# Thinning of semaphore waits in the pair pipeline: per-pair degree slots, column staging waits, window and pre-activation waits, and the order of ACT work in a step

A Trainium2 kernel in raw Bass, reviewed for correctness before it was run.

## The reference

~~~python
import numpy as np
import jax
import jax.numpy as jnp
def _softmax(x, axis=-1):
    return jax.nn.softmax(x, axis=axis)
def _gelu(x):
    return jax.nn.gelu(x, approximate=True)
def _silu(x):
    return jax.nn.silu(x)
def _sigmoid(x):
    return jax.nn.sigmoid(x)
def _layernorm(x, axis=-1, eps=1e-05):
    m = jnp.mean(x, axis=axis, keepdims=True)
    v = jnp.var(x, axis=axis, keepdims=True)
    return (x - m) / jnp.sqrt(v + eps)
def _scatter_add(tgt, idx, src, axis=0):
    return tgt.at[idx].add(src)
def _segment_sum(src, seg, n):
    return jax.ops.segment_sum(src, seg, n)
kernel_name = 'mk_gnn_resnorm_d1_gnn_r8_6c7342'
def setup_inputs(seed: int=0):
    np.random.seed(seed)
    _w = jnp.asarray
    def _rec_inputs():
        import jax
        import jax.numpy as jnp
        _gk = jax.random.key(seed)
        x = -0.0005121 + 1.001 * jax.random.normal(jax.random.fold_in(_gk, 1), (12500, 64), jnp.float32)
        _s = jax.random.randint(jax.random.fold_in(_gk, 2), (100000,), 0, 12500, jnp.int32)
        _d = jax.random.randint(jax.random.fold_in(_gk, 3), (100000,), 0, 12500, jnp.int32)
        _loop = jnp.arange(12500, dtype=jnp.int32)
        src = jnp.concatenate([_s, _d, _loop])
        dst = jnp.concatenate([_d, _s, _loop])
        _o = jnp.argsort(dst, stable=True)
        src = src[_o]
        dst = dst[_o]
        edge_attr_32 = 0.000216709 + 1.00012 * jax.random.normal(jax.random.fold_in(_gk, 12), (212500, 32), jnp.float32)
        return (x, src, dst, edge_attr_32)
    x, src, dst, edge_attr_32 = _rec_inputs()
    def _L0_gnn_setup():
        import jax, jax.numpy as jnp
        import numpy as np
        N_NODES = 6250
        N_EDGES = 100000
        D_NODE = 64
        D_EDGE = 32
        D_HID = 128
        def _mlp(x, W1, b1, W2, b2):
            return jax.nn.relu(x @ W1 + b1) @ W2 + b2
        key = jax.random.key(seed)
        ks = jax.random.split(key, 12)
        inp = {'nodes': jax.random.normal(ks[0], (N_NODES, D_NODE), dtype=jnp.float32), 'row': jax.random.randint(ks[1], (N_EDGES,), 0, N_NODES, dtype=jnp.int32), 'col': jax.random.randint(ks[2], (N_EDGES,), 0, N_NODES, dtype=jnp.int32), 'edge_features': jax.random.normal(ks[3], (N_EDGES, D_EDGE), dtype=jnp.float32)}
        d_in_msg = 2 * D_NODE + D_EDGE
        inp['mW1'] = jax.random.normal(ks[4], (d_in_msg, D_HID), dtype=jnp.float32) / np.sqrt(d_in_msg)
        inp['mb1'] = jnp.zeros((D_HID,), dtype=jnp.float32)
        inp['mW2'] = jax.random.normal(ks[5], (D_HID, D_NODE), dtype=jnp.float32) / np.sqrt(D_HID)
        inp['mb2'] = jnp.zeros((D_NODE,), dtype=jnp.float32)
        d_in_upd = 2 * D_NODE
        inp['uW1'] = jax.random.normal(ks[6], (d_in_upd, D_HID), dtype=jnp.float32) / np.sqrt(d_in_upd)
        inp['ub1'] = jnp.zeros((D_HID,), dtype=jnp.float32)
        inp['uW2'] = jax.random.normal(ks[7], (D_HID, D_NODE), dtype=jnp.float32) / np.sqrt(D_HID)
        inp['ub2'] = jnp.zeros((D_NODE,), dtype=jnp.float32)
        return inp
    _L0_gnn_all = _L0_gnn_setup()
    _L0_gnn_in = {k: v for k, v in _L0_gnn_all.items() if k in ('mW1', 'mb1', 'mW2', 'mb2', 'uW1', 'ub1', 'uW2', 'ub2')}
    del _L0_gnn_all
    return {'x': x, 'src': src, 'dst': dst, 'edge_attr_32': edge_attr_32, 'L0_gnn_mW1': _L0_gnn_in['mW1'], 'L0_gnn_mb1': _L0_gnn_in['mb1'], 'L0_gnn_mW2': _L0_gnn_in['mW2'], 'L0_gnn_mb2': _L0_gnn_in['mb2'], 'L0_gnn_uW1': _L0_gnn_in['uW1'], 'L0_gnn_ub1': _L0_gnn_in['ub1'], 'L0_gnn_uW2': _L0_gnn_in['uW2'], 'L0_gnn_ub2': _L0_gnn_in['ub2']}
def reference(x, src, dst, edge_attr_32, L0_gnn_mW1, L0_gnn_mb1, L0_gnn_mW2, L0_gnn_mb2, L0_gnn_uW1, L0_gnn_ub1, L0_gnn_uW2, L0_gnn_ub2):
    import jax
    import jax.numpy as jnp
    def _L0_gnn_ref(nodes, row, col, edge_features, mW1, mb1, mW2, mb2, uW1, ub1, uW2, ub2):
        import jax, jax.numpy as jnp
        import numpy as np
        N_NODES = 6250
        N_EDGES = 100000
        D_NODE = 64
        D_EDGE = 32
        D_HID = 128
        def _mlp(x, W1, b1, W2, b2):
            return jax.nn.relu(x @ W1 + b1) @ W2 + b2
        msg_in = jnp.concatenate([nodes[row], nodes[col], edge_features], axis=-1)
        messages = _mlp(msg_in, mW1, mb1, mW2, mb2)
        aggregated = jax.ops.segment_sum(messages, col, num_segments=nodes.shape[0])
        upd_in = jnp.concatenate([nodes, aggregated], axis=-1)
        return _mlp(upd_in, uW1, ub1, uW2, ub2)
    x = _layernorm(x + _L0_gnn_ref(x, src, dst, edge_attr_32, L0_gnn_mW1, L0_gnn_mb1, L0_gnn_mW2, L0_gnn_mb2, L0_gnn_uW1, L0_gnn_ub1, L0_gnn_uW2, L0_gnn_ub2), axis=-1)
    return x
_drawn_inputs = setup_inputs
def setup_inputs(seed=0):
    import zlib
    import numpy as np
    out = dict(_drawn_inputs(seed))
    spreads = {'L0_gnn_mb1': (0.0, 0.1),
     'L0_gnn_mb2': (0.0, 0.1),
     'L0_gnn_ub1': (0.0, 0.437),
     'L0_gnn_ub2': (0.0, 0.358)}
    factors = {}
    for name, (base, spread) in spreads.items():
        noise = np.random.default_rng([zlib.crc32(name.encode()), seed]).standard_normal(out[name].shape)
        drawn = base * np.exp(spread * noise) if base else spread * noise
        out[name] = jnp.asarray(drawn.astype(out[name].dtype))
    for name, factor in factors.items():
        out[name] = (out[name] * factor).astype(out[name].dtype)
    return out
~~~

## The kernel before

This version passed the check below.

Parts that the change does not touch are left out, as marked.

~~~python
from contextlib import ExitStack
from itertools import count as count_up
import concourse.bass as bass
from concourse import mybir
F32 = mybir.dt.float32
I32 = mybir.dt.int32
U8 = mybir.dt.uint8
ALU = mybir.AluOpType
ACT = mybir.ActivationFunctionType
AX_X = mybir.AxisListType.X
P = 128
N, E = 12500, 212500
D, DE, H = 64, 32, 128
EPS = 1e-5
TILES = 4
GE = TILES * P
PT = 2 * TILES
PW = PT * P
NG = -(-E // GE)
PAIRS = -(-E // PW)
SLOTS = 4
ITERS = PAIRS // SLOTS
LAST_PAIR = PAIRS - 1
LAST_COUNT = E - LAST_PAIR * PW
TAIL = LAST_COUNT - GE
ET = -(-E // P)
WIN = P - DE
WMAX = N - WIN
NC = 256
NP = NC // 2
CHUNKS = N // NC
LAST = (N - CHUNKS * NC) // 2
LAG = 6
ENDS = CHUNKS + 1 - (ITERS - LAG)
TURN = 8
RING = TURN * NC
DEG = 96
BLOCKS = CHUNKS + 1
PLACE_MAX = N - 1 + CHUNKS * NC
XZ = (BLOCKS - 1) * 2 * NC + 2 * NC + N - CHUNKS * NC
HIGH = (1 << 14) - NC
NEAR_END = PAIRS - 3
XC = PT * P
XN = N // XC
XLAST = (N - XN * XC) // 4
XL = 2
TABLE = [(q, P if q < XN else XLAST) for q in range(XN + 1)]
RAW = 6
FIRST = RAW + 1
PREP = 3
TWOS = 10
DFIRST = 6 * SLOTS
SI, SR = LAST_PAIR // 3, 3
ZEROS_ACT = (1, 3)
ZEROS_DVE = (0, 2, 4, 5, 6)
Q_FITS = 7
Q_WEIGHTS = 8
Q_DST = 4
Q_PAIRS = 8
X_AFTER = {0: 3, 1: 4, 3: 5, 5: 6}
ONES = 100
UPD, Y, SQUARES, SCALE, STORE, PUT = 0, 1, 2, 3, 4, 5
STAGES = ((UPD,), (Y,), (SQUARES,), (SCALE, PUT))
EARLY = 16
COL_FROM = 11
COL_EVERY = 2
COL_TILE = PT - 1
COL_ACT = 60
COL_LOADS = (12, 16, 12, 12, 8)
COL_DVE = 32
COL_GROUP = 6
DVE_FROM = COL_ACT
assert sum(COL_LOADS) == COL_ACT and all(n % 4 == 0 for n in COL_LOADS)
WORD = 4
COL_MADE = 6
BASE = 16512 + NC * WORD
TAB = (PAIRS + 2) // 2
LAST_ROWS = TILES - 1
LAST_TILES = ((LAST_ROWS, P), (TILES, TAIL))
GR = H + 1
SUM_ROWS = -(-(N + P) // P) * P
# ... lines 82 to 87 left out
def gnn_kernel(nc, x, xT, srcT, dst, dstT, edgeT, mW1, mb1, mW2T, mb2, uW1, ub1, uW2, ub2, out):
    table_src = nc.dram_tensor("table_src", (N, H), F32, kind="Internal").ap()
    table_dst = nc.dram_tensor("table_dst", (N, H), F32, kind="Internal").ap()
    sums_d = nc.dram_tensor("sums_d", (SUM_ROWS, GR), F32, kind="Internal").ap()
    with ExitStack() as ctx:
        def sb(name, shape, dt=F32):
            return ctx.enter_context(nc.sbuf_tensor(name, shape, dt))
        def pb(name, shape):
            return ctx.enter_context(nc.psum_tensor(name, shape, F32))
        def sem(name):
            return ctx.enter_context(nc.semaphore(name))
# ... lines 99 to 103 left out
        start_b = sb("start_b", [P, PAIRS])
        both_i = sb("both_i", [DE + 1, PAIRS], I32)
        start_i = both_i[0:1, :]
        ring_i = both_i[DE:DE + 1, :]
        idx_all = sb("idx_all", [P, PAIRS * PT], I32)
        raw_x = sb("raw_x", [P, RAW - SLOTS, PT, D])
        gath = sb("gath", [P, SLOTS, PW])
        onehot = sb("onehot", [P, SLOTS, PT * WIN])
        lhs = sb("lhs", [P, SLOTS, PW])
        rhs = sb("rhs", [P, SLOTS, H])
        xwin = sb("xwin", [D + 1, SLOTS, WIN])
        hid = sb("hid", [P, SLOTS, PW])
        deg = sb("deg", [P, SLOTS])
        place = sb("place", [P, PAIRS])
        lane = sb("lane", [P, 1])
        col_f = sb("col_f", [P, 2 * TAB])
        col_tab = sb("col_tab", [P, 2, P], I32)
        col_x = sb("col_x", [D, SLOTS, P])
        root = sb("root", [P, 1])
        ident = sb("ident", [P, P])
        iota = sb("iota", [P, WIN])
        ones = sb("ones", [P, P])
        w_src = sb("w_src", [P, H])
        w_dst = sb("w_dst", [D + 1, H])
        mw2t = sb("mw2t", [D, H])
# ... lines 129 to 268 left out
        block = ctx.enter_context(nc.Block())
        def after(eng, s, value):
            if not isinstance(value, int) or value > 0:
                eng.wait_ge(s, value)
        def let(eng):
            eng.sem_inc(passed, 1)
        def cols(start, count):
            return slice(start, start + count) if isinstance(start, int) else bass.ds(start, count)
        def spot(n):
            return n + n // NC * NC + NC
        def chunk(c, count):
            return cols(c * 2 * NC + NC, count)
        def sums_of(c, count):
            return cols(c * 2 * NC, count)
        def pair(it, k, back=0):
            it, k = it + (k - back) // SLOTS, (k - back) % SLOTS
            p = it * SLOTS + k
            return None if isinstance(p, int) and not 0 <= p < PAIRS else (p, it, k)
        def is_last(p):
            return isinstance(p, int) and p == LAST_PAIR
        def hot(k, j, m):
            return onehot[0:m, k, j * WIN:(j + 1) * WIN]
        def win(p, k):
            at = 2 * P + (p // 2 * P if isinstance(p, int) and p < PREP else 0)
            return ps_sum[(k + 1) % 2][0:WIN, at:at + P]
        def parts(p):
            return ((0, TILES, P), (TILES, 1, TAIL)) if is_last(p) else ((0, PT, P),)
        def tiles_of(p):
            return [(first + j, m) for first, t, m in parts(p) for j in range(t)]
        def rows_of(p):
            return LAST_ROWS if is_last(p) else PT
        def count_of(p):
            return LAST_COUNT if is_last(p) else PW
        def steps_for_pre(p):
            return 0 if isinstance(p, int) and p < 0 else p + 2 if is_raw(p) else p
        def steps_for_sum(p):
            return 0 if isinstance(p, int) and p < 0 else p + 3
        def steps_for_window(p):
# ... lines 307 to 342 left out
        def raw(r, j):
            return hid[:, r, j * D:(j + 1) * D] if r < SLOTS else raw_x[:, r - SLOTS, j, :]
        def has_cols(p):
            return COL_FROM <= p < PAIRS and (p - COL_FROM) % COL_EVERY == 0
        def col_tile(p):
# ... lines 348 to 352 left out
        def col_batches(p):
            return sum(has_cols(q) for q in range(COL_FROM, p + 1))
        def col_before(p):
            return next((q for q in range(p - SLOTS, COL_FROM - 1, -SLOTS) if has_cols(q)), None)
        def first_cols(p):
# ... lines 358 to 391 left out
            for n in range(0, len(regs), COL_GROUP):
                of = [two_columns(nc.vector, *regs[n + j:n + j + 2]) for j in range(0, len(regs[n:n + COL_GROUP]), 2)]
                for two in of:
                    for col in two:
                        nc.vector.lower_ap(col)
                for j, (first, second) in enumerate(of):
                    at = start + n + 2 * j
                    ins = nc.vector.tensor_tensor(to[:, at:at + 2].bitcast(I32), first, second, ALU.bitwise_or)
            return ins
        def wait_cols(eng, p):
            if p == COL_FROM:
                eng.wait_ge(cols_tabled, 6)
            if col_before(p) is not None:
                eng.wait_ge(pe_steps, steps_for_pre(col_before(p)))
            let(eng)
        def src_by_tile(p, j, m):
            return bass.IndirectOffsetOnAxis(ap=idx_all[0:m, p * PT + j:p * PT + j + 1], axis=0)
        HALVES = (slice(0, DFIRST * PT), slice(DFIRST * PT, NG * TILES))
        def free(c, slot):
            return c - slot if isinstance(c, int) else c
        def all_nodes(eng, node, looped=True):
            for c in range(1 if looped else CHUNKS):
                for k in range(UPD, STORE + 1):
                    node(c, k, NP)
            if looped:
                with eng.Fori(1, CHUNKS) as c:
                    for k in range(UPD, STORE + 1):
# ... lines 419 to 454 left out
        def _(sp):
# ... lines 456 to 458 left out
            def load_pair(p, it, k):
# ... lines 460 to 462 left out
                here = dst[cols(p * PW, count)].rearrange("(a n) -> a n", a=1)
                sp.dma_start(dst_t[0:WIN, k, 0:count], here.broadcast_to([WIN, count])).then_inc(dst_b_in[k], 16)
            def load_two(p, it, k):
                count = count_of(p) + count_of(p + 1)
                sp.wait_ge(pe_steps, steps_for_pre(p + 1 - SLOTS))
                to = lhs[WIN:P, k:k + 2, :].rearrange("p s n -> p (s n)")[:, 0:count]
                sp.dma_start(to, edgeT[:, cols(p * PW, count)]).then_inc(edge_two_in[k // 2], 16)
                here = dst[cols(p * PW, count)].rearrange("(a n) -> a n", a=1)
                to = dst_t[0:WIN, k:k + 2, :].rearrange("p s n -> p (s n)")[:, 0:count]
                sp.dma_start(to, here.broadcast_to([WIN, count])).then_inc(dst_two_in[k // 2], 16)
            win_regs = []
            def load_window(p, it, k):
                if isinstance(p, int) and SLOTS <= p < SLOTS + PREP:
                    sp.wait_ge(first_wins, 1)
                elif not (isinstance(p, int) and p < SLOTS):
                    sp.wait_ge(pe_steps, steps_for_window(p - SLOTS))
                if p < SLOTS:
                    start = sp.value_load(start_i[0:1, cols(p, 1)], min_val=0, max_val=WMAX)
# ... lines 481 to 534 left out
            with sp.Else():
                for p in range(PREP):
                    sp.wait_ge(edge_in[p], 16)
                    sp.wait_ge(dst_b_in[p], 16)
                    sp.wait_ge(win_in[p], 16)
                sp.wait_ge(win_in[PREP], 16)
                sp.wait_ge(idx_rest_in, 16)
                sp.wait_ge(onehot_made, 2)
                sp.wait_ge(lhs_made, 2)
                sp.dma_start(mb1b, mb1.broadcast_to([P, H])).then_inc(mb1_in, 16)
                sp.wait_ge(g_zero, 1)
                sp.dma_start(sums_d.rearrange("(r p) g -> p r g", p=P),
                             g_new.rearrange("p (a g) -> p a g", a=1).broadcast_to([P, SUM_ROWS // P, GR])).then_inc(g_cleared, 16)
                def load(t, m):
                    if isinstance(t, int) and t == 0:
# ... lines 550 to 565 left out
        def _(pool):
# ... lines 567 to 586 left out
            for r in range(RAW):
                if r > 0:
                    pool.wait_ge(raw_got[r - 1], 16 * PT)
                for j in range(PT):
                    pool.indirect_dma_start(raw(r, j), None, x, src_by_tile(r, j, P)).then_inc(raw_got[r], 16)
            pool.wait_ge(fits_ready, 1)
            fit = pool.value_load(fits[0:1, 0:1], min_val=0, max_val=1)
            stored(pool, 0)
            def step(it, k):
# ... lines 596 to 601 left out
                for n, (j, m) in enumerate(tiles):
                    if n == 1 and p + 1 == EARLY:
                        pool.wait_ge(idx_last_in, 16)
                    if n == len(tiles) - 1 and RAW + SLOTS <= p + 1 < PAIRS:
                        pool.wait_ge(hsum_made, p + 1 - SLOTS + 1)
                    pool.indirect_dma_start(gath[0:m, k, j * H:(j + 1) * H], None, table_src, src_by_tile(p, j, m)).then_inc(gathered[k], 16)
            with pool.If(fit == 1):
                pool.wait_ge(idx_rest_in, 16)
                pairs(pool, step, lambda *chunk: None, lambda i: None)
            with pool.Else():
                stored(pool, 1)
                pool.wait_ge(lhs_made, 2)
                for p in range(PREP):
                    pool.wait_ge(edge_in[p], 16)
# ... lines 616 to 623 left out
                def tile(t, m):
                    pool.wait_ge(g_isrc_in, t * 16 + 16)
                    pool.wait_ge(g_idst_in, t * 16 + 16)
                    after(pool, g_put, t * 16)
                    let(pool)
                    for got, table, ix, done in ((g_src, table_src, g_isrc, g_src_got), (g_dst, table_dst, g_idst, g_dst_got),
                                                 (g_old, sums_d, g_idst, g_old_got)):
                        pool.indirect_dma_start(got[0:m, :], None, table,
                                                bass.IndirectOffsetOnAxis(ap=ix[0:m, :], axis=0)).then_inc(done, 16)
                    pool.wait_ge(g_done, t + 1)
                    let(pool)
                    pool.indirect_dma_start(sums_d, bass.IndirectOffsetOnAxis(ap=g_iout[0:m, :], axis=0),
                                            g_new[0:m, :], None).then_inc(g_put, 16)
                tiles(pool, tile)
        @block.tensor
        def _(pe):
            pe.wait_ge(weights_in, 16)
            def window(p, it, k):
                pe.wait_ge(win_in[k], it * 16 + 16)
                pe.wait_ge(edge_w_in, 16)
                if not (isinstance(p, int) and p < PREP):
                    pe.wait_ge(rhs_made, p - 1)
                return nc.tensor.matmul(win(p, k), xwin[:, k, :], w_dst[:, :], start=True, stop=True)
            def turn_raw(p):
                pe.wait_ge(raw_got[p], 16 * PT)
                after(pe, hid_made, p - 1)
                for j in range(PT):
                    mm = nc.tensor.transpose(ps_pre[p % 2][0:D, j * P:(j + 1) * P], raw(p, j), ident[:, :])
                mm.then_inc(raw_turned, 1)
            zeroed = {i: (xdeg_zero_act, n + 1) for n, i in enumerate(ZEROS_ACT)}
            zeroed |= {i: (xdeg_zero_dve, n + 2) for n, i in enumerate(ZEROS_DVE)}
            def make_rows(phase, q, m):
                kk, w = ((P, w_src), (D, w_dst))[phase]
                pe.wait_ge(x_in[q // XL], 16)
                pe.wait_ge(*zeroed[q // XL])
                after(pe, rows_out[phase], q - 1)
                for j in range(PT if m == P else 4):
# ... lines 661 to 664 left out
            for q, m in TABLE:
                make_rows(0, q, m)
                if q == Q_FITS:
# ... lines 668 to 670 left out
                    nc.tensor.matmul(ps_sum[0][0:1, PAIRS:PAIRS + 1], bad_x[:, :], ones[0:1, 0:1], start=False, stop=True)
                    nc.tensor.matmul(ps_sum[0][:, 0:SI * SR], ones[0:SI, :], spread[:, :, :].rearrange("p i k -> p (i k)"),
                                     start=True, stop=True)
                    nc.tensor.matmul(ps_sum[0][:, SI * SR:PAIRS], ones[0:1, :], low_x[:, :],
                                     start=True, stop=True).then_inc(bad_summed, 1)
                if q == Q_WEIGHTS:
                    pe.wait_ge(node_w_in, 16 * 7)
                    nc.tensor.matmul(ps_node[:, 0:H], mw2t[:, :], uw1b[:, :], start=True, stop=True)
                    nc.tensor.matmul(ps_node[0:DEG + 1, H:2 * H], mb2c[:, :], uw1b[:, :], start=True, stop=True).then_inc(node_w, 1)
            pe.wait_ge(fits_ready, 1)
            fit = pe.value_load(fits[0:1, 0:1], min_val=0, max_val=1)
            def pre(p, it, k):
                to = ps_pre[k % 2]
                pe.wait_ge(lhs_made, p + 1)
                edges_here(pe, p, it, k)
                pe.wait_ge(rhs_made, p + 1)
                if is_raw(p):
                    pe.wait_ge(raw_copied, p + 1)
                    pe.wait_ge(raw_zero, 1)
                    for j in range(PT):
                        nc.tensor.matmul(to[:, j * H:(j + 1) * H], lhs[:, k, j * P:(j + 1) * P], rhs[:, k, :], start=True, stop=False)
                        mm = nc.tensor.matmul(to[:, j * H:(j + 1) * H], raw_t[:, j * P:(j + 1) * P], w_src[:, :], start=False, stop=True)
                    mm.then_inc(raw_pre, 1)
                    return
                pe.wait_ge(hsum_made, p - 1)
                for j, m in tiles_of(p):
                    by_cols = has_cols(p) and (j == col_tile(p) or j == TILES and is_last(p))
                    mm = nc.tensor.matmul(to[0:m, j * H:(j + 1) * H], lhs[:, k, j * P:j * P + m], rhs[:, k, :], start=True,
                                          stop=not by_cols)
                    if by_cols:
                        if j == col_tile(p):
                            pe.wait_ge(cols_act, col_batches(p) + is_last(p))
                            pe.wait_ge(cols_dve, 2 * col_batches(p))
                        of = col_x[:, k if j == col_tile(p) else PAIRS % SLOTS, 0:m]
                        mm = nc.tensor.matmul(to[0:m, j * H:(j + 1) * H], of, w_src[0:D, :], start=False, stop=True)
                return mm
            def summing(p, it, k):
                bank = ps_sum[k % 2]
                pe.wait_ge(hid_made, p + 1)
                if is_last(p):
                    pe.wait_ge(last_made, len(LAST_TILES))
                pe.wait_ge(onehot_made, p + 1)
                after(pe, added, 2 * (p - 1))
                pe.wait_ge(rhs_made, min(p + SLOTS, PAIRS) if isinstance(p, int) else p + SLOTS)
                for j, m in tiles_of(p):
                    nc.tensor.matmul(bank[:, 0:WIN], hid[0:m, k, j * H:(j + 1) * H], hot(k, j, m),
                                     start=(j == 0), stop=(m == TAIL or j == PT - 1))
                return nc.tensor.matmul(bank[:, P:P + WIN], deg[0:WIN, k:k + 1].broadcast_to([WIN, P]), ident[0:WIN, 0:WIN],
                                        start=True, stop=True)
            def step(it, k):
                before = pair(it, k, 1)
                if it * SLOTS + k == COL_MADE + 1:
                    pe.wait_ge(cols_listed, 2)
                    for half in range(2):
                        ins = nc.tensor.transpose(ps_node[0:TAB, half * P:(half + 1) * P], col_f[:, half * TAB:(half + 1) * TAB], ident[:, :])
                    ins.then_inc(cols_turned, 1)
                if before and is_raw(before[0]) and before[0] > 0:
                    turn_raw(before[0])
                if pair(it, k, 2):
                    done = summing(*pair(it, k, 2))
                if before and is_raw(before[0]):
                    pre(*before)
                if pair(it, k, -1) and not is_raw(pair(it, k, -1)[0]):
                    done = pre(*pair(it, k, -1))
                if pair(it, k, -PREP):
                    done = window(*pair(it, k, -PREP))
                done.then_inc(pe_steps, 1)
            def tail(i):
                if i in (0, 2):
                    summing(*pair(ITERS, 0, 2 - i // 2)).then_inc(pe_steps, 1)
            def node(c, k, m, i=0, general=False):
                bank = ps_ends[i]
                if k == UPD:
# ... lines 744 to 761 left out
                    nc.tensor.matmul(bank[:, 0:2 * m], w_x[DEG:DEG + 1, :], degs, start=False, stop=False)
                    nc.tensor.matmul(bank[:, 0:2 * m], w_x[0:D, :], xz[0:D, at], start=False, stop=True).then_inc(upd_pre, 1)
                if k == Y:
                    if c == 0:
# ... lines 766 to 782 left out
            with pe.Else():
# ... lines 784 to 787 left out
                def tile(t, m):
                    pe.wait_ge(g_e_in, t * 16 + 16)
                    pe.wait_ge(g_col, t + 1)
                    nc.tensor.matmul(ps_pre[0][0:m, 0:H], g_e[:, 0:m], g_w, start=True, stop=True)
                    nc.tensor.transpose(ps_turn[0][0:m, 0:m], g_col_b[0:m, 0:m], ident[0:m, 0:m]).then_inc(g_mm, 1)
                    pe.wait_ge(g_ready, t + 1)
                    nc.tensor.matmul(ps_sum[0][0:m, 0:GR], g_same[0:m, 0:m], g_h[0:m, :], start=True, stop=True).then_inc(g_comb, 1)
                tiles(pe, tile)
                def part(b, m):
                    pe.wait_ge(g_back, b * 16 + 16)
                    after(pe, g_copied, 2 * b)
                    nc.tensor.transpose(ps_turn[0][:, 0:m], g_old[0:m, 0:H], ident[0:m, 0:m])
                    nc.tensor.transpose(ps_turn[1][0:DEG + 1, 0:m], g_old[0:m, GR - DEG - 1:GR], ident[0:m, 0:m]).then_inc(g_turn, 1)
                blocks(pe, part)
                all_nodes(pe, lambda c, k, m: node(c, k, m, 0, True), looped=False)
        @block.scalar
        def _(act):
# ... lines 805 to 820 left out
            def copy_raw(p):
                act.wait_ge(raw_turned, p + 1)
                after(act, raw_pre, p)
                nc.scalar.copy(raw_t[0:D, :], ps_pre[p % 2][0:D, :]).then_inc(raw_copied, 1)
            def copy_window(p, it, k):
                act.wait_ge(first_wins, 1) if isinstance(p, int) and p < PREP else act.wait_ge(pe_steps, steps_for_window(p))
                after(act, added, 2 * (p - SLOTS))
                nc.scalar.copy(rhs[0:WIN, k, :], win(p, k)).then_inc(rhs_made, 1)
# ... lines 829 to 847 left out
            def relu_raw(p):
                after(act, pe_steps, steps_for_sum(p - SLOTS))
                act.wait_ge(raw_pre, p + 1)
                nc.scalar.activation(hid[:, p % SLOTS, :], ps_pre[p % 2][:, :], ACT.Relu).then_inc(hid_made, 1)
                act.wait_ge(hid_made, p + 1)
                act.sem_inc(hsum_made, 1)
            def relu(p, it, k):
                act.wait_ge(hsum_made, p + 1)
                h = hid[:, k, 0:rows_of(p) * H]
                nc.scalar.activation(h, h, ACT.Relu).then_inc(hid_made, 1)
            def relu_last(p, it, k):
                act.wait_ge(pe_steps, steps_for_pre(p))
                for j, m in LAST_TILES:
                    at = slice(j * H, (j + 1) * H)
                    nc.scalar.activation(hid[0:m, k, at], ps_pre[k % 2][0:m, at], ACT.Relu).then_inc(last_made, 1)
            def step(it, k):
                before = pair(it, k, 1)
                if before and is_raw(before[0]):
                    if before[0] > 0:
                        copy_raw(before[0])
                    relu_raw(before[0])
                elif before:
                    relu(*before)
                p = it * SLOTS + k
                to = (k + 2) % SLOTS
                if has_cols(p + 2):
                    if p + 2 == COL_FROM:
                        first_regs(p + 2)
                    held = act_regs.pop() + load_regs(act, p + 2, COL_LOADS[0], COL_LOADS[1])
                    copy_batch(act, nc.scalar.copy, to, 0, held)
                    start = len(held)
                    for count in COL_LOADS[2:]:
                        done = copy_batch(act, nc.scalar.copy, to, start, load_regs(act, p + 2, start, count))
                        start += count
                    done.then_inc(cols_act, 1)
                if p + 2 >= COL_FROM and has_cols(p + 3):
                    first_regs(p + 3)
                if p + 2 == LAST_PAIR:
                    act.wait_ge(pe_steps, steps_for_pre(PAIRS - SLOTS))
                    let(act)
                    held = load_regs(act, PAIRS, 0, TAIL)
                    copy_batch(act, nc.scalar.copy, PAIRS % SLOTS, 0, held).then_inc(cols_act, 1)
                if pair(it, k, 1 - PREP) and pair(it, k, 1 - PREP)[0] >= PREP:
                    copy_window(*pair(it, k, 1 - PREP))
            def tail(i):
                if i == 0:
                    relu_last(*pair(ITERS, 0, 1))
                if i == 1:
                    relu(*pair(ITERS, 0, 1))
            def node(c, k, m, i=0):
                if k == UPD:
                    act.wait_ge(upd_pre, c + 1)
                    after(act, y_pre, free(c, i))
                    nc.scalar.activation(upd[:, i, 0:2 * m], ps_ends[i][:, 0:2 * m], ACT.Relu, bias=ub1c[:, 0:1]).then_inc(upd_made, 1)
                if k == SQUARES:
                    act.wait_ge(y_pre, c + 1)
                    after(act, yout_made, free(c, i))
                    for j in range(2):
                        nc.scalar.activation(sq[0:m, i, j, :], ps_ends[i][0:m, 2 * P + j * D:2 * P + (j + 1) * D], ACT.Square,
                                             accum_out=stat[0:m, i, 2, j:j + 1]).then_inc(var_made, 1)
                    act.wait_ge(var_made, 2 * c + 2)
                    nc.scalar.activation(stat[0:m, i, 3, :], stat[0:m, i, 2, :], ACT.Sqrt, bias=eps[0:m, 0:1],
# ... lines 910 to 931 left out
        def _(dve):
# ... lines 933 to 953 left out
            for lo, hi, ba in sets:
                link(nc.vector.tensor_scalar(lo, lo, float(WMAX), None, ALU.min))
                link(nc.vector.tensor_tensor(hi, hi, lo, ALU.subtract))
                link(nc.vector.tensor_scalar(hi, hi, float(WIN - 1), 0.0, ALU.subtract, ALU.max))
                nc.vector.tensor_reduce(ba, hi, AX_X, ALU.add).then_inc(bad_made, 1)
            low_by_row = low[:, :].rearrange("p (a r) -> p a r", a=1).broadcast_to([SI, SI, SR])
            diagonal = ident[0:SI, 0:SI].rearrange("p (i a) -> p i a", a=1).broadcast_to([SI, SI, SR])
# ... lines 961 to 968 left out
            link(nc.vector.tensor_tensor(latest[:, :], latest[:, :], ps_sum[0][0:1, PAIRS:PAIRS + 1], ALU.add))
            nc.vector.tensor_scalar(fits[:, :], latest[:, :], 0.0, None, ALU.is_equal).then_inc(fits_ready, 1)
            nc.vector.tensor_copy(start_i[:, :], ps_sum[0][0:1, 0:PAIRS])
            link(nc.vector.tensor_copy(start_b[:, :], ps_sum[0][:, 0:PAIRS]))
            link(nc.vector.tensor_copy(ps_iota[:, WIN:WIN + PAIRS], start_b[:, :]))
            def relative(half):
# ... lines 975 to 981 left out
                starts = ps_iota[:, WIN + groups_of.start:WIN + groups_of.stop].rearrange("p (s a) -> p s a", a=1)
                nc.vector.tensor_tensor(by_group, by_group, starts.broadcast_to([P, count, PT]), ALU.subtract).then_inc(dst_made, 1)
                dve.wait_ge(dst_made, 2 * half + 2)
            relative(0)
            link(nc.vector.tensor_scalar(place[:, :], start_b[:, :], lane[:, 0:1], None, ALU.add))
            link(nc.vector.tensor_copy(ps_iota[:, 0:WIN], iota[:, :]))
            dve.sem_inc(starts_ready, 1)
            def onehots(p, it, k):
                after(dve, pe_steps, steps_for_sum(p - SLOTS))
                for first, t, m in parts(p):
                    to = onehot[0:m, k, first * WIN:(first + t) * WIN].rearrange("p (t w) -> p t w", t=t)
                    at = dst_rel[0:m, cols(p * PT + first, t)].rearrange("p (t a) -> p t a", a=1)
                    nums = ps_iota[0:m, 0:WIN].rearrange("p (a w) -> p a w", a=1)
                    ins = nc.vector.tensor_tensor(to, nums.broadcast_to([m, t, WIN]), at.broadcast_to([m, t, WIN]), ALU.is_equal)
                ins.then_inc(onehot_made, 1)
            def turned(p, it, k):
                count = count_of(p)
                dst_here(dve, p, it, k)
                after(dve, pe_steps, steps_for_sum(p - SLOTS))
                whole = lhs[0:WIN, k, 0:count]
                nc.vector.tensor_scalar(whole, whole.bitcast(I32), place[0:WIN, cols(p, 1)], 0.0, ALU.is_equal,
                                        ALU.add, accum_out=deg[0:WIN, k:k + 1]).then_inc(lhs_made, 1)
            for p in range(2):
                turned(p, 0, p)
                onehots(p, 0, p)
            nc.vector.memset(xz_by[:, 0:5, 0:NC], 0.0).then_inc(cleared, 1)
            nc.vector.memset(xz_by[0:D, 5:BLOCKS, 0:NC], 0.0).then_inc(cleared, 1)
            nc.vector.memset(xz[0:D, BLOCKS * 2 * NC:XZ], 0.0).then_inc(cleared, 1)
            for i in range(1, -(-N // RING)):
                ins = (nc.vector.tensor_scalar(turns, start_b[DE:DE + 1, :], float(RING), None, ALU.is_ge) if i == 1 else
                       nc.vector.scalar_tensor_tensor(out=turns, in0=start_b[DE:DE + 1, :], scalar=float(i * RING), in1=turns, op0=ALU.is_ge, op1=ALU.add))
                link(ins)
            nc.vector.scalar_tensor_tensor(out=ring_i[:, :], in0=turns, scalar=float(-RING), in1=start_b[DE:DE + 1, :], op0=ALU.mult,
                                           op1=ALU.add).then_inc(rings_made, 1)
            dve.wait_ge(fits_ready, 1)
            fit = dve.value_load(fits[0:1, 0:1], min_val=0, max_val=1)
            def add_gathered(p, it, k):
                if isinstance(p, int) and p == RAW:
                    dve.wait_ge(hsum_made, RAW)
                dve.wait_ge(pe_steps, steps_for_pre(p))
                dve.wait_ge(gathered[k], got(p))
                if first_cols(p):
# ... lines 1024 to 1026 left out
                at = slice(0, rows_of(p) * H)
                nc.vector.tensor_tensor(hid[:, k, at], ps_pre[k % 2][:, at], gath[:, k, at], ALU.add).then_inc(hsum_made, 1)
                if first_cols(p + SLOTS):
                    dve.wait_ge(hsum_made, p + 1)
# ... lines 1031 to 1034 left out
                dve.load(regs, ring_i[0:1, p:p + SLOTS])
                starts.update((p + i, reg) for i, reg in enumerate(regs))
            def place_sums(p):
                at = bass.ds(dve.snap(starts.pop(p), donate=True, min_val=0, max_val=RING - 1), WIN)
                dve.lower_ap(agg[:, at])
                dve.lower_ap(deg_sum[:, at])
                return at
            def add_sums(p, it, k, at=None):
                if at is None:
                    at = place_sums(p)
                dve.wait_ge(pe_steps, steps_for_sum(p))
                after(dve, added, 2 * p)
                after(dve, ring_zero, zeroed[0])
                nc.vector.tensor_tensor(agg[:, at], agg[:, at], ps_sum[k % 2][:, 0:WIN], ALU.add).then_inc(added, 1)
                nc.vector.tensor_tensor(deg_sum[:, at], deg_sum[:, at], ps_sum[k % 2][DEG:DEG + 1, P:P + WIN], ALU.add).then_inc(added, 1)
            zeroed = [0]
            def clear(at):
                for sums in (agg, deg_sum):
                    nc.vector.memset(sums[:, at], 0.0).then_inc(ring_zero, 1)
                    zeroed[0] += 1
            def step(it, k):
                if isinstance(it, int) and (it, k) == (1, 0):
                    relative(1)
                before = pair(it, k, 1)
                if before and not is_raw(before[0]):
                    add_gathered(*before)
                if not (isinstance(it, int) and pair(it, k)[0] < 2):
                    onehots(*pair(it, k))
                p = it * SLOTS + k
                if p % SLOTS == SLOTS - 1:
# ... lines 1065 to 1071 left out
                if p == COL_MADE + 2:
# ... lines 1073 to 1080 left out
                    nc.vector.scalar_tensor_tensor(out=table, in0=table, scalar=float(WORD), in1=high_i[0:TAB, :, :], op0=ALU.mult,
                                                   op1=ALU.add).then_inc(cols_tabled, 1)
                    dve.wait_ge(cols_tabled, 3)
                    for to, low in parts_of:
                        nc.vector.tensor_scalar(to, to, low, None, ALU.add).then_inc(cols_tabled, 1)
                if has_cols(p + 1):
                    to, start = (k + 1) % SLOTS, DVE_FROM + COL_DVE
# ... lines 1088 to 1109 left out
            def node(c, k, m, i=0, general=False):
                whole = [m, 2, D]
                if k == SCALE:
# ... lines 1113 to 1117 left out
                    yc = ps_ends[i][0:m, 2 * P:2 * P + 2 * D].rearrange("p (j f) -> p j f", j=2)
                    nc.vector.tensor_tensor(yout[0:m, i, :, :], yc, inv.broadcast_to(whole), ALU.mult).then_inc(yout_made, 1)
                    if not general and c + TURN <= CHUNKS:
                        clear(cols(c * NC % RING, NC))
# ... lines 1122 to 1128 left out
            for i, w in enumerate((uw2, cent)):
                m = w.shape[0]
                nc.vector.scalar_tensor_tensor(out=w[:, :], in0=total[0:m, i:i + 1].broadcast_to([m, D]), scalar=-1.0 / D,
                                               in1=w[:, :], op0=ALU.mult, op1=ALU.add).then_inc(centred, 1)
            with dve.If(fit == 1):
                dve.wait_ge(rings_made, 1)
                pairs(dve, step, node, tail)
            with dve.Else():
# ... lines 1137 to 1139 left out
                for q, m in TABLE:
# ... lines 1141 to 1143 left out
                    nc.vector.tensor_tensor(rows[1][0:m, q % SLOTS, 0:n * H].rearrange("p (j h) -> p j h", j=n),
                                            ps_pre[q % 2][0:m, 0:n * H].rearrange("p (j h) -> p j h", j=n),
                                            mb1b[0:m, :].rearrange("p (a h) -> p a h", a=1).broadcast_to([m, n, H]),
                                            ALU.add).then_inc(rows_out[1], 1)
                stored(dve, 1)
                nc.vector.memset(g_new, 0.0).then_inc(g_zero, 1)
# ... lines 1150 to 1152 left out
                def tile(t, m):
# ... lines 1154 to 1157 left out
                    then(nc.vector.tensor_copy(g_dcol[0:m, :], g_idst[0:m, :]), 1)
                    nc.vector.tensor_copy(g_col_b[0:m, :], g_dcol[0:m, :].broadcast_to([m, P])).then_inc(g_col, 1)
                    dve.wait_ge(g_mm, t + 1)
                    then(nc.vector.tensor_scalar(g_same[0:m, 0:m], ps_turn[0][0:m, 0:m], g_dcol[0:m, :], None, ALU.is_equal), 2)
# ... lines 1162 to 1172 left out
                    dve.wait_ge(g_comb, t + 1)
                    nc.vector.tensor_tensor(g_new[0:m, :], g_old[0:m, :], ps_sum[0][0:m, 0:GR], ALU.add).then_inc(g_done, 1)
                tiles(dve, tile)
                all_nodes(dve, lambda c, k, m: node(c, k, m, 0, True))
def kernel(**inputs):
# ... lines 1178 to 1193 left out
    for name, a in zip(names, laid):
        a = _np.ascontiguousarray(a)
        arrays[f"in_{name}_dram"] = a
        args.append(nc.dram_tensor(f"in_{name}_dram", a.shape, _mybir.dt.from_np(a.dtype), kind="ExternalInput").ap())
    args.append(nc.dram_tensor("out_0_dram", (N, D), F32, kind="ExternalOutput").ap())
# ... lines 1199 to 1202 left out
~~~

## The change

The edge loop runs pairs of 1024 edges through SP, Pool, PE, ACT and DVE, and each engine spends sequencer time on waits that other waits already imply. The change gives the degree column eight slots instead of four, so that `turned` need not wait for the sum four pairs back. It drops waits on `edge_w_in`, `rhs_made`, `pe_steps` and `ring_zero` that an earlier wait of the same engine covers. On ACT the window copy moves between the first and the later column batches, so that PE gets `rhs_made` sooner.

~~~diff
--- before.py
+++ after.py
@@ -112,9 +112,9 @@
         lhs = sb("lhs", [P, SLOTS, PW])
         rhs = sb("rhs", [P, SLOTS, H])
         xwin = sb("xwin", [D + 1, SLOTS, WIN])
         hid = sb("hid", [P, SLOTS, PW])
-        deg = sb("deg", [P, SLOTS])
+        deg = sb("deg", [P, 2 * SLOTS])
         place = sb("place", [P, PAIRS])
         lane = sb("lane", [P, 1])
         col_f = sb("col_f", [P, 2 * TAB])
         col_tab = sb("col_tab", [P, 2, P], I32)
@@ -283,8 +283,10 @@
         def pair(it, k, back=0):
             it, k = it + (k - back) // SLOTS, (k - back) % SLOTS
             p = it * SLOTS + k
             return None if isinstance(p, int) and not 0 <= p < PAIRS else (p, it, k)
+        def deg_of(p):
+            return deg[0:WIN, p % (2 * SLOTS):p % (2 * SLOTS) + 1]
         def is_last(p):
             return isinstance(p, int) and p == LAST_PAIR
         def hot(k, j, m):
             return onehot[0:m, k, j * WIN:(j + 1) * WIN]
@@ -400,11 +402,8 @@
             return ins
         def wait_cols(eng, p):
             if p == COL_FROM:
                 eng.wait_ge(cols_tabled, 6)
-            if col_before(p) is not None:
-                eng.wait_ge(pe_steps, steps_for_pre(col_before(p)))
-            let(eng)
         def src_by_tile(p, j, m):
             return bass.IndirectOffsetOnAxis(ap=idx_all[0:m, p * PT + j:p * PT + j + 1], axis=0)
         HALVES = (slice(0, DFIRST * PT), slice(DFIRST * PT, NG * TILES))
         def free(c, slot):
@@ -639,10 +638,11 @@
         def _(pe):
             pe.wait_ge(weights_in, 16)
             def window(p, it, k):
                 pe.wait_ge(win_in[k], it * 16 + 16)
-                pe.wait_ge(edge_w_in, 16)
-                if not (isinstance(p, int) and p < PREP):
+                if isinstance(p, int) and p < PREP:
+                    pe.wait_ge(edge_w_in, 16)
+                elif p < PREP + 2:
                     pe.wait_ge(rhs_made, p - 1)
                 return nc.tensor.matmul(win(p, k), xwin[:, k, :], w_dst[:, :], start=True, stop=True)
             def turn_raw(p):
                 pe.wait_ge(raw_got[p], 16 * PT)
@@ -682,10 +682,10 @@
             def pre(p, it, k):
                 to = ps_pre[k % 2]
                 pe.wait_ge(lhs_made, p + 1)
                 edges_here(pe, p, it, k)
-                pe.wait_ge(rhs_made, p + 1)
                 if is_raw(p):
+                    pe.wait_ge(rhs_made, p + 1)
                     pe.wait_ge(raw_copied, p + 1)
                     pe.wait_ge(raw_zero, 1)
                     for j in range(PT):
                         nc.tensor.matmul(to[:, j * H:(j + 1) * H], lhs[:, k, j * P:(j + 1) * P], rhs[:, k, :], start=True, stop=False)
@@ -714,9 +714,9 @@
                 pe.wait_ge(rhs_made, min(p + SLOTS, PAIRS) if isinstance(p, int) else p + SLOTS)
                 for j, m in tiles_of(p):
                     nc.tensor.matmul(bank[:, 0:WIN], hid[0:m, k, j * H:(j + 1) * H], hot(k, j, m),
                                      start=(j == 0), stop=(m == TAIL or j == PT - 1))
-                return nc.tensor.matmul(bank[:, P:P + WIN], deg[0:WIN, k:k + 1].broadcast_to([WIN, P]), ident[0:WIN, 0:WIN],
+                return nc.tensor.matmul(bank[:, P:P + WIN], deg_of(p).broadcast_to([WIN, P]), ident[0:WIN, 0:WIN],
                                         start=True, stop=True)
             def step(it, k):
                 before = pair(it, k, 1)
                 if it * SLOTS + k == COL_MADE + 1:
@@ -859,8 +859,12 @@
                 act.wait_ge(pe_steps, steps_for_pre(p))
                 for j, m in LAST_TILES:
                     at = slice(j * H, (j + 1) * H)
                     nc.scalar.activation(hid[0:m, k, at], ps_pre[k % 2][0:m, at], ACT.Relu).then_inc(last_made, 1)
+            def window_at(it, k):
+                at = pair(it, k, 1 - PREP)
+                if at and at[0] >= PREP:
+                    copy_window(*at)
             def step(it, k):
                 before = pair(it, k, 1)
                 if before and is_raw(before[0]):
                     if before[0] > 0:
@@ -875,8 +879,10 @@
                         first_regs(p + 2)
                     held = act_regs.pop() + load_regs(act, p + 2, COL_LOADS[0], COL_LOADS[1])
                     copy_batch(act, nc.scalar.copy, to, 0, held)
                     start = len(held)
+                window_at(it, k)
+                if has_cols(p + 2):
                     for count in COL_LOADS[2:]:
                         done = copy_batch(act, nc.scalar.copy, to, start, load_regs(act, p + 2, start, count))
                         start += count
                     done.then_inc(cols_act, 1)
@@ -886,10 +892,8 @@
                     act.wait_ge(pe_steps, steps_for_pre(PAIRS - SLOTS))
                     let(act)
                     held = load_regs(act, PAIRS, 0, TAIL)
                     copy_batch(act, nc.scalar.copy, PAIRS % SLOTS, 0, held).then_inc(cols_act, 1)
-                if pair(it, k, 1 - PREP) and pair(it, k, 1 - PREP)[0] >= PREP:
-                    copy_window(*pair(it, k, 1 - PREP))
             def tail(i):
                 if i == 0:
                     relu_last(*pair(ITERS, 0, 1))
                 if i == 1:
@@ -996,12 +1000,11 @@
                 ins.then_inc(onehot_made, 1)
             def turned(p, it, k):
                 count = count_of(p)
                 dst_here(dve, p, it, k)
-                after(dve, pe_steps, steps_for_sum(p - SLOTS))
                 whole = lhs[0:WIN, k, 0:count]
                 nc.vector.tensor_scalar(whole, whole.bitcast(I32), place[0:WIN, cols(p, 1)], 0.0, ALU.is_equal,
-                                        ALU.add, accum_out=deg[0:WIN, k:k + 1]).then_inc(lhs_made, 1)
+                                        ALU.add, accum_out=deg_of(p)).then_inc(lhs_made, 1)
             for p in range(2):
                 turned(p, 0, p)
                 onehots(p, 0, p)
             nc.vector.memset(xz_by[:, 0:5, 0:NC], 0.0).then_inc(cleared, 1)
@@ -1043,12 +1046,15 @@
                 if at is None:
                     at = place_sums(p)
                 dve.wait_ge(pe_steps, steps_for_sum(p))
                 after(dve, added, 2 * p)
-                after(dve, ring_zero, zeroed[0])
+                if zeroed[0] > awaited[0]:
+                    dve.wait_ge(ring_zero, zeroed[0])
+                    awaited[0] = zeroed[0]
                 nc.vector.tensor_tensor(agg[:, at], agg[:, at], ps_sum[k % 2][:, 0:WIN], ALU.add).then_inc(added, 1)
                 nc.vector.tensor_tensor(deg_sum[:, at], deg_sum[:, at], ps_sum[k % 2][DEG:DEG + 1, P:P + WIN], ALU.add).then_inc(added, 1)
             zeroed = [0]
+            awaited = [0]
             def clear(at):
                 for sums in (agg, deg_sum):
                     nc.vector.memset(sums[:, at], 0.0).then_inc(ring_zero, 1)
                     zeroed[0] += 1
~~~

## The check

The check is the build for the chip, then a run in the instruction-level simulator with its race detector on. The run must end, and the outputs must be finite and agree with the reference within bounds. The ways it can end:

A. it passes
B. a data race: two accesses to the same memory (SBUF, PSUM or DRAM) that nothing orders, a PSUM bank conflict among them
C. a semaphore race: a wait that different increments can meet, or an increment or clear that is not ordered with a wait and can change what the wait sees
D. deadlock or hang: instructions wait on each other for ever, whether the build finds the cycle, the simulator stops, or the run times out
E. NaN or inf turns up in an output or on the way
F. wrong values: finite, but they differ from the reference by more than the check allows
G. a read of memory that was never written or still holds another tile's data, or an access out of bounds
H. the build refuses the kernel: no space, an operand or instruction that the hardware rules do not allow, or a check of the builder such as low-precision accumulation
I. the chip stops the program with an error

## The review, before the run

Counting base: PE step s ends with `pe_steps` = s+1. In step s PE runs `summing(s-2)`, `pre(s+1)` for a pair that is not raw, and `window(s+3)`. Hence `steps_for_sum(p)` = p+3, and `steps_for_pre(p)` = p, or p+2 for raw pairs.

**1. `deg` without the `pe_steps` wait in `turned`.** DVE writes slot p%8 and PE reads it in `summing(p)`. The previous reader of the slot is `summing(p-8)`, finished at `pe_steps` p-5. The prologue makes pairs 0 and 1, and `turned(p)` falls in DVE step p-1. There `add_gathered(p-2)` has waited for p-2, or `onehots(p-1)` for p-2. The dst DMA into the same `lhs` slot independently waits for `pre(p-4)`, at least p-4. All exceed p-5. For p=8 the need is 3 and the DMA waits for 6, since pair 4 is raw. Four slots would not have sufficed; eight do.

**2. `lhs[0:WIN, k]` in `turned`.** The write is in place over the DMA's bytes. `load_two` waits for `steps_for_pre(p + 1 - SLOTS)`, and `dst_here` waits for the DMA, so `pre(p-4)` has finished reading. The dropped wait guarded only `deg`.

**3. `window(p)` without `rhs_made` for p≥5.** It overwrites `window(p-2)` and needs `rhs_made` ≥ p-1. It runs in step s=p-3 after `summing(s-2)`, which waits for `min((s-2)+4, PAIRS)` = s+2 = p-1, exactly enough. Steps 0 and 1 have no `summing`; these are windows 3 and 4, and `elif p < PREP + 2` keeps their wait. `edge_w_in` is still awaited in the first three windows, earlier on PE.

**4. `pre(p)` without `rhs_made`.** It needs p+1 in step s=p-1. `summing(s-2)` precedes it in the step and waits for s+2 = p+1. Pair 6 gets 7 from `summing(3)`, and pair 207 gets 208 from `summing(204)`. Raw pairs keep the wait.

**5. PSUM banks of `ps_sum`.** `window(s+3)` and `summing(s-2)` share bank s%2. `added` ≥ 2(s-3) clears DVE's earlier reader, and `rhs_made` ≥ s+2 clears ACT's copy. `copy_window(s+3)` still waits for `added` ≥ 2(s-1), so DVE and ACT do not read that bank together.

**6. `col_x` reuse.** The wait for `pre(q-4)`, `pe_steps` q-4, is gone. ACT copies for pair q in step q-2 after `relu(q-3)`, which waits for `hsum_made` ≥ q-2. DVE gives that in `add_gathered(q-3)` after `pe_steps` ≥ q-3. DVE's second part runs in step q-1. Its first part is in omitted lines, but any point after `add_gathered(q-4)` is enough. The tail tile keeps its own wait.

**7. Missing `let`.** Only pair 11 still waits there, for `cols_tabled` ≥ 6, followed by a register load. `wait_ge` directly before `value_load` is already used for `fits`. No shown code waits on `passed`.

**8. ACT order and deadlock.** `copy_window(s+2)` needs `window(s+2)` from PE step s-1 and `add_sums(s-3)`. The delayed columns belong to pair s+2, first used in PE step s+1. That step's `summing(s-1)` needs `rhs_made` s+3 anyway, so no cycle forms. The batches still total 28+12+12+8 = 60 columns with one `cols_act` increment.

**9. `ring_zero`.** `zeroed` and `awaited` are trace-time counters in unrolled code. DVE waits once for each new maximum, and later additions follow in program order. The general path neither clears nor calls `add_sums`.

**10. Build, data and numerics.** `deg` grows by 16 bytes per partition. The visible tensors leave room, though some allocations are omitted. `BASE` is an address near the start of SBUF, so a tensor this late should not move `xz`. All 96 used rows of each `deg` slot are written before PE reads them. Arithmetic is unchanged.

Least trust: item 6, since DVE's first column batch and the call sites of `wait_cols` are not shown.

A 0.89, B 0.05, C 0.01, D 0.015, E 0.003, F 0.012, G 0.005, H 0.014, I 0.001
Forecast: A.

## The result

The version passed the check. It also gave the right result on a Trainium2 chip.

## Which parts matter

Each of these was run through the same check:

- the change without its part at lines 404 to 644 (from `if col_before(p) is not None:`) of the kernel before: passed the check
- the change without its part at lines 890 to 1003 (from `if pair(it, k, 1 - PREP) and pair(it, k, 1 - PREP)[0] >= PREP:`) of the kernel before: failed with a data race ("RaceCondition: Single-core race (core 0) / WRITE(rhs) without proper synchronization with prior op WRITE(rhs) which is Activation instruction #38, but this WRITE is only synchronized with Activation instructions through #37. / Prior Instruction I-14002 : ACT TensorCopy wait:S[pe_steps]>=1 out=[dt.float32@rhs_set+384:[[512, 96], [1, 128]]] in=[dt.float32@ps_sum0_set+256:[[512, 96], [1, 128]]]  update:S[rhs_made]++1")
- the change without its part at lines 1047 to 1051 (from `after(dve, ring_zero, zeroed[0])`) of the kernel before: passed the check

## Why

**What the runs decide.** The whole change passes and gave the right result on the chip. In two separate runs it also passes with the old code back at lines 404 to 644 (`wait_cols` and `window`) and at lines 1047 to 1051 (`ring_zero`). Passing the check therefore does not depend on either of those edits: the kernel passes with the waits and without them.

**The failing run.** Leaving out lines 890 to 1003 restores the old `copy_window` call at the end of ACT's `step`, while the new `window_at(it, k)` stays. Each window from pair 3 on is then copied twice. The tool's text fits: `rhs_set+384` is slot 3, `ps_sum0_set+256` is `win(3, 3)`, and the missing order is against an earlier write of `rhs` by ACT itself. The second copy waits on `pe_steps`, which is already met, and on nothing that follows the first copy. So the removal is the other half of the move.

That run also put back the old `turned`, which writes `deg[0:WIN, k:k + 1]` while PE reads `deg_of(p)`. Pairs with p%8 of 4 or more would have read columns that no code shown writes. The race was reported first, so the run says nothing about whether the dropped `pe_steps` wait in `turned` was needed.

**`deg`.** Slot p%8 was last read by `summing(p-8)`, finished at `pe_steps` p-5. `load_two` refills the same `lhs` slot only after `steps_for_pre(p + 1 - SLOTS)`, and `turned` waits for that load through `dst_here`. For pairs loaded that way this gives at least p-4; the wait in `load_pair` is in omitted lines. With four slots the last reader would be `summing(p-4)`, finished at p-1, and the DMA path alone would not cover it (not run).

**`rhs` before `pre`.** For a pair that is not raw, PE step p-1 runs `summing(p-3)` first. It waits for `min(p + SLOTS, PAIRS)` with p-3 in place of p, which is p+1: exactly the dropped value. One less in that wait would let `pre` read `rhs` before ACT's copy (not run).

**`window`.** In step p-3, `summing(p-5)` has waited for p-1. Steps 0 and 1 have no `summing`, so `elif p < PREP + 2` keeps the wait for windows 3 and 4. With `PREP + 1`, window 4 would write `ps_sum[1]` at columns 256 on while ACT might still read window 2 from columns 384 on of that tensor. Window 3 asked for `rhs_made` 2 and the raw `pre(0)` asks for 1, both short of the 3 needed; whether the `raw_copied` wait in `pre(0)` also follows the copy of window 2 lies in omitted lines (not run).

**`col_x`.** ACT fills its columns of pair q's slot after `relu(q-3)`, which needs `hsum_made` q-2. DVE gives that after `pe_steps` q-3. The slot's last reader, `pre(q-4)`, is finished at q-4.

**`ring_zero`.** `awaited` skips a wait only for a count DVE has already waited for. A new `clear` raises `zeroed`, so the next addition waits again.

**Not settled.** The hunks for `pre`, for the declaration and PE read of `deg`, and for the new place of the window copy were not left out singly. The dropped `let` calls passed, but nothing shown tells what `passed` is for.

## On a chip

This version also gave the right result on the chip, but one right run does not show every timing. The VectorE page measures that a DVE instruction reading what the one before it just wrote can see stale data without a semaphore; that the skipped waits are already met rests on the code.

## The review in hindsight

The forecast was right. Items 1, 3 and 4 decided it: each put the dropped wait beside the one that implies it, with numbers, for example "waits for `min((s-2)+4, PAIRS)` = s+2 = p-1, exactly enough", and item 3 looked separately at steps 0 and 1, where no `summing` runs. The run with the `wait_cols` and `window` waits back and the run with the `ring_zero` wait back also passed, which agrees with items 3, 6 and 9.

There is one gap. Item 8 treated the moved window copy as a question of deadlock and of column counts. It did not state that the copy happens exactly once per pair, nor what orders two ACT writes to one `rhs` slot. The failing run shows that the detector checks exactly this, within one engine. The code answers it: the old call is removed, and `copy_window(p)` waits for `steps_for_window(p)`, the end of the PE step with `window(p)`. The `pre` that read the previous copy runs in an earlier PE step or, for a raw pair, earlier in that same step.

Item 3 says, for p≥5, that window p overwrites window p-2, and that holds. Window 4 differs, since window 2 sits at other columns of the same tensor, but its wait is kept.

## What to carry to other kernels

When a wait is dropped as redundant, name the earlier wait on the same engine that implies it, work out both values, and check the first trips, where the implying instruction may not run yet. When an instruction is moved, check that the old call is gone: here a second copy by the same engine into the same slot was reported as a race. A part left out of a change can fail for a mixture of old and new code, so read the tool's operands before concluding that a dropped wait was needed.
